# A change to a kernel

A Trainium2 kernel in raw Bass. Each change is traced through the code before it is run; then its result is given, and at the end why.

## The inputs

The reference program's inputs, by name, type and shape:

~~~text
L0_attn_a_x: float32 [4, 1024, 128]
L0_attn_a_Wk: float32 [128, 128]
L0_attn_a_Wq: float32 [128, 128]
L0_attn_a_Wv: float32 [128, 128]
L0_attn_a_Wo: float32 [128, 128]
L0_attn_a_bo: float32 [128]
L0_attn_a_kln_w: float32 [8]
L0_attn_a_kln_b: float32 [8]
L0_attn_a_qln_w: float32 [8]
L0_attn_a_qln_b: float32 [8]
L0_attn_b_ternary_factor_u: float32 [1024, 128]
L0_attn_b_ternary_factor_v: float32 [1024, 128]
L0_ffn_ln1_g: float32 [128]
L0_ffn_ln1_b: float32 [128]
L0_ffn_attn_w: float32 [128, 128]
L0_ffn_ln2_g: float32 [128]
L0_ffn_ln2_b: float32 [128]
L0_ffn_gate_w: float32 [8, 128]
L0_ffn_gate_proj: float32 [8, 512, 128]
L0_ffn_up_proj: float32 [8, 512, 128]
L0_ffn_down_proj: float32 [8, 128, 512]
~~~

## The kernel

This version passes the check below. Parts that the changes do not touch are left out, as marked.

~~~python
# ... lines 1 to 4 stand in the diff
F32R = mybir.dt.float32r
BF16 = mybir.dt.bfloat16
U32 = mybir.dt.uint32
I32 = mybir.dt.int32
ALU = mybir.AluOpType
ACT = mybir.ActivationFunctionType
AX = mybir.AxisListType
P = 128
BATCH, SEQ, DIM = 4, 1024, 128
TILES = SEQ // P
ALL = BATCH * TILES
HALF = 512
EPS = 1e-5
HEADS, HD = 16, 8
GROUP = 4
GROUPS = HEADS // GROUP
STACK = P // GROUP
# ... lines 22 to 24 left out
EXPERTS, INTER = 8, 512
BLOCKS = INTER // P
UNITS = EXPERTS * BLOCKS
GTOK = 4
TOP = 2
UNROLL = 8
HALVES = 2
HALF_NB = -(-(TOP * ALL // HALVES + EXPERTS - 1) // UNROLL) * UNROLL
NB = HALVES * HALF_NB
AHEAD = 6
# ... lines 35 to 39 left out
class Link:
    def __init__(self, eng, sem, base=0):
        self.eng, self.sem, self.base, self.n = eng, sem, base, 0
    def __call__(self, ins):
        self.n += 1
        ins.then_inc(self.sem, 1)
        self.eng.wait_ge(self.sem, self.base + self.n)
def row_moments(dve, link, stats, mean, spread, work, tiles, spread_twice=None):
# ... lines 48 to 50 left out
    link(dve.scalar_tensor_tensor(out=work, in0=work, scalar=0.25, in1=work, op0=ALU.mult, op1=ALU.mult))
    link(dve.tensor_tensor(spread, stats[:, 0:tiles, 2], stats[:, 0:tiles, 5], ALU.add))
    link(dve.scalar_tensor_tensor(out=spread, in0=spread, scalar=1.0 / DIM, in1=work, op0=ALU.mult, op1=ALU.add))
# ... lines 54 to 61 left out
def clear_semaphores(nc, sems):
    with nc.Block() as block:
        @block.gpsimd
        def _(pool):
            numbers = sorted(s.num for s in sems)
            while numbers:
# ... lines 68 to 70 left out
                pool.sem_clear(range(numbers[0], numbers[0] + n))
                del numbers[:n]
def setup_phase(nc, d, k):
    with ExitStack() as ctx, ExitStack() as phase:
        def sb(name, shape, dt=F32):
            return ctx.enter_context(nc.sbuf_tensor(name, shape, dt))
        sems = []
        def sem(name):
            sems.append(ctx.enter_context(nc.semaphore(name)))
            return sems[-1]
# ... lines 81 to 87 left out
        x_in, attn_in, small_in, vec_in, col_in = (
            sem(n) for n in ("x_in", "attn_in", "small_in", "vec_in", "col_in"))
        ident_zero, ident_done, consts_done, ones_done, ident16_done, vec_full, small_full, copied = (
            sem(n) for n in ("ident_zero", "ident_done", "consts_done", "ones_done", "ident16_done", "vec_full", "small_full", "copied"))
        below_ones, below_done, clear_zero, rows_counted, row_doubled = (
            sem(n) for n in ("below_ones", "below_done", "clear_zero", "rows_counted", "row_doubled"))
        centre, apart_zero, other_zero = (sem(n) for n in ("centre", "apart_zero", "other_zero"))
# ... lines 95 to 97 left out
        def _(sp):
# ... lines 99 to 108 left out
            sp.dma_start(small_raw[0:EXPERTS, 1, :], d["gate_w"]).then_inc(small_in, 16)
# ... lines 110 to 115 left out
        def _(act):
            act.wait_ge(small_full, 1)
            act.copy(k["attn_wT"][:, :], small_turned[:, 0:DIM])
            act.copy(k["gate_wT"][:, :], small_turned[:, DIM:DIM + EXPERTS]).then_inc(copied, 1)
        @block.gpsimd
        def _(pool):
# ... lines 122 to 139 left out
        def _(dve):
# ... lines 141 to 153 left out
            dve.tensor_reduce(head_sums[:, :], by_head, AX.X, ALU.add).then_inc(centre, 1)
# ... lines 155 to 159 left out
            dve.tensor_scalar(row_twice[:, :], row_numbers[:, 0:1], 2.0, None, ALU.mult).then_inc(row_doubled, 1)
# ... lines 161 to 166 left out
        def _(pe):
# ... lines 168 to 173 left out
            pe.transpose(small_turned[:, DIM:DIM + EXPERTS], small_raw[0:EXPERTS, 1, :],
                         k["ident"][0:EXPERTS, 0:EXPERTS]).then_inc(small_full, 1)
# ... lines 176 to 181 left out
def attention_phase(nc, d, k):
    RINGS = 6
    HALVES_OF = 2
    HALF_T = TILES // HALVES_OF
    SCORE_UNITS, MAX_UNITS = 38, 39
# ... lines 187 to 190 left out
    with ExitStack() as ctx, ExitStack() as phase:
        def sb(name, shape, dt=F32):
            return ctx.enter_context(nc.sbuf_tensor(name, shape, dt))
        sems = []
        def sem(name):
            sems.append(ctx.enter_context(nc.semaphore(name)))
            return sems[-1]
# ... lines 198 to 220 left out
        x_in, rows_clear, link_sem, var_ready, dev_ready, z_ready, stack_ready, shift_ready = (
            sem(n) for n in ("a_x_in", "a_rows_clear", "a_link", "a_var_ready", "a_dev_ready", "a_z_ready", "a_stack_ready", "a_shift_ready"))
        squares_ready, rstd_ready, scaled_done, affine_done, v_ready = (
            sem(n) for n in ("a_squares_ready", "a_rstd_ready", "a_scaled_done", "a_affine_done", "a_v_ready"))
        first_var, first_dev, rounded = sem("a_first_var"), sem("a_first_dev"), sem("a_rounded")
        unit_full, kept, weighed, o_free, k_spread = (sem(n) for n in ("a_unit_full", "a_kept", "a_weighed", "a_o_free", "a_k_spread"))
        unit_free = [sem(f"a_unit_free{i}") for i in range(RINGS)]
# ... lines 228 to 249 left out
        SCORES, MAXES = list(score_units()), list(max_units())
# ... lines 251 to 256 left out
        def sequence(g, prev, prep, follows):
            first_stack = 4 if g == GROUPS - 1 else 0
            begin, end, made = PLACE[first_stack + 4], 36, 0
            for i in range(SCORE_UNITS):
# ... lines 261 to 272 left out
                if follows and begin <= i <= end:
                    upto = -(-MAX_UNITS * (i - begin + 1) // (end - begin + 1))
# ... lines 275 to 340 left out
        def _(sp):
# ... lines 342 to 375 left out
        def _(pe):
# ... lines 377 to 397 left out
            def maxima_unit(u, G, g, n, stacks=()):
                qt, h, heads, k0, k1, masked, _ = MAXES[n]
# ... lines 400 to 511 left out
        def _(act):
# ... lines 513 to 603 left out
        def _(pool):
            def square(nb, a, heads=slice(0, HEADS)):
                one = qk[:, :, a, heads, :]
                pool.tensor_tensor(qk_sq[:, a, :, heads, :], one, one, ALU.mult).then_inc(squares_ready, 1)
            def affine(nb, a, heads=slice(0, HEADS)):
# ... lines 609 to 611 left out
                pool.tensor_tensor(one, one, qk_rstd[:, a, :, heads].unsqueeze(3).broadcast_to(rows), ALU.mult).then_inc(scaled_done, 1)
                for i in range(2):
                    w = k["ln_rows"][:, (2 * a + i) * HD:(2 * a + i + 1) * HD].unsqueeze(1).unsqueeze(1).broadcast_to(rows)
                    pool.wait_ge(scaled_done, 4 * nb + 2 * (1 - a) + i + 1)
                    pool.tensor_tensor(one, one, w, (ALU.mult, ALU.add)[i]).then_inc((scaled_done, affine_done)[i], 1)
# ... lines 617 to 629 left out
            def keep(u, G, j, made):
                u.wait_emptied(pool, made)
                pool.tensor_tensor(steps[:, j:j + 1], ones_column, ones_column, ALU.add)
                mine = prob[j % 2][:, :, j * P:(j + 1) * P]
# ... lines 634 to 678 left out
        def _(dve):
# ... lines 680 to 695 left out
            def square_sums(link, nb, heads=slice(0, HEADS)):
# ... lines 697 to 701 left out
                dve.tensor_scalar(var, var, 1.0 / HD, EPS, ALU.mult, ALU.add).then_inc(var_ready, 1)
            def head_rstd(nb, heads=slice(0, HEADS)):
                dve.wait_ge(dev_ready, 2 * nb + 2)
                dve.reciprocal(qk_rstd[:, :, :, heads], qk_dev[:, :, :, heads]).then_inc(rstd_ready, 1)
            def first_group(u, link):
# ... lines 707 to 718 left out
                dve.tensor_scalar(var, var, 1.0 / HD, EPS, ALU.mult, ALU.add).then_inc(first_var, 1)
# ... lines 720 to 742 left out
            def maxima_unit(u, n):
                qt, h, heads, k0, k1, _, part = MAXES[n]
# ... lines 745 to 748 left out
            def shift(u, link, g, n, made):
                u.wait_emptied(dve, made)
                mine, heads = slice(n * HALF_T, (n + 1) * HALF_T), slice(g * GROUP, (g + 1) * GROUP)
# ... lines 752 to 755 left out
                dve.scalar_tensor_tensor(out=lo.bitcast(F32R), in0=maxima[:, mine, :, 0], scalar=-1.0, in1=hi,
                                         op0=ALU.mult, op1=ALU.subtract).then_inc(shift_ready, 1)
            def normalise(u, link, g, n):
                src = u.next()
                u.wait_full(dve)
                mine = slice(n * HALF_T, (n + 1) * HALF_T)
                o = src[:, :].rearrange("p (t h s) -> p t h s", t=HALF_T, s=STACK)
                link(dve.reciprocal(o_den[:, mine, :], o[:, :, :, HD]))
                dve.tensor_tensor(o_tok[:, mine, g * GROUP:(g + 1) * GROUP, :], o[:, :, :, 0:HD],
                                  o_den[:, mine, :].unsqueeze(3).broadcast_to([P, HALF_T, GROUP, HD]), ALU.mult).then_inc(u.free(), 1)
            def add_out(u, link, b, n):
# ... lines 767 to 770 left out
                dve.tensor_tensor(proj[:, n * HALF_T:(n + 1) * HALF_T, :], o, bo, ALU.add).then_inc(u.free(), 1)
# ... lines 772 to 842 left out
def moe_phase(nc, d, k, name, first_time, out_dram=None):
    GROUPS_ALL = ALL // GTOK
    HALF_GROUPS = GROUPS_ALL // HALVES
    COLS = GTOK * DIM
    DOWNS = EXPERTS
    CHUNKS = 3 * EXPERTS
    RAWS = 12
    FACTOR_PARTS = CH * DIM // HALF
# ... lines 851 to 857 stand in the diff
            return ctx.enter_context(nc.sbuf_tensor(f"{name}_{n}", shape, dt))
        sems = []
        def sem(n):
            sems.append(ctx.enter_context(nc.semaphore(f"{name}_{n}")))
            return sems[-1]
        def pair(n):
            return [ctx.enter_context(nc.psum_tensor(f"{name}_{n}{i}", [P, HALF], F32)) for i in range(2)]
# ... lines 865 to 869 left out
        logits, pick, other, chosen = (sb(n, [P, ALL, EXPERTS]) for n in ("logits", "pick", "other", "chosen"))
        count0, count1, place = (sb(n, [P, HALF_TILES, EXPERTS]) for n in ("count0", "count1", "place"))
        rank = sb("rank", [P, EXPERTS])
        blocks_int = sb("blocks_int", [P, EXPERTS], U32)
        blocks, first0, first1 = (sb(n, [P, EXPERTS]) for n in ("blocks", "first0", "first1"))
        at_block = sb("at_block", [P, HALF_NB, EXPERTS])
# ... lines 876 to 878 left out
        best, second, first_at = (sb(n, [P, ALL]) for n in ("best", "second", "first_at"))
        ratio, share = k["ratio"], k["share"]
        raw = [k[n][:, i * HALF:(i + 1) * HALF] for n in ("uv", "uvT") for i in range(FACTOR_PARTS)]
        raw += [sb(f"raw{i}", [P, HALF])[:, :] for i in range(RAWS - len(raw))]
        w_hi, w_lo = ([sb(f"w_{part}{i}", [P, UNITS * P], F32R) for i in range(2)] for part in ("hi", "lo"))
        w_down = sb("w_down", [P, UNITS * DIM])
        t_rows = [sb(f"t_rows{i}", [P, ROW]) for i in range(UNROLL)]
        goes_to = [sb(f"goes_to{i}", [P, 1], U32) for i in range(UNROLL)]
        t32 = [sb(f"t32{i}", [P, P]) for i in range(2)]
        t_hi, t_lo = ([sb(f"{n}{i}", [P, P], F32R) for i in range(2)] for n in ("t_hi", "t_lo"))
        silu = [sb(f"silu{i}", [P, HALF]) for i in range(2)]
        inner = [sb(f"inner{i}", [P, HALF]) for i in range(2)]
        innerT = [sb(f"innerT{i}", [P, HALF]) for i in range(2)]
        y_rows = [sb(f"y_rows{i}", [P, DIM]) for i in range(RING)]
        sent_rows, back_rows = k["sent_rows", name], k["back_rows"]
        landing = [h[:, :], norm_all[:, :, :].rearrange("p t e -> p (t e)")]
        norm, normT = inner, silu
# ... lines 896 to 902 stand in the diff
        link_sem, stats_done, var_ready, dev_ready, scale_ready = (
            sem(n) for n in ("link", "stats_done", "var_ready", "dev_ready", "scale_ready"))
        y_done, norm_ready, turn_full, normT_ready, product_full, product_free = (
            sem(n) for n in ("y_done", "norm_ready", "turn_full", "normT_ready", "product_full", "product_free"))
        norm_kept, gap_ready, ratio_ready = (sem(n) for n in ("norm_kept", "gap_ready", "ratio_ready"))
        chosen_ready, counts_full, places_ready, table_ready, x_summed = (
            sem(n) for n in ("chosen_ready", "counts_full", "places_ready", "table_ready", "x_summed"))
        sent, scattered = (k[n, name] for n in ("sent", "scattered"))
        sems.extend(sent)
        if not first_time:
            sems.extend(scattered)
        loaded = [sem(f"loaded{i}") for i in range(UNROLL)]
        t_turned, t32_ready, goes_ready, t_hi_ready, t_lo_ready, gate_full, up_full, inner_turned, y_full, y_ready = (
            sem(n) for n in ("t_turned", "t32_ready", "goes_ready", "t_hi_ready", "t_lo_ready", "gate_full", "up_full",
                             "inner_turned", "y_full", "y_ready"))
        silu_ready, inner_ready, innerT_ready = (
            [sem(f"{n}{i}") for i in range(2)] for n in ("silu_ready", "inner_ready", "innerT_ready"))
        landed = [sem(f"landed{g}") for g in range(GROUPS_ALL)]
        first_added, token_done = sem("first_added"), sem("token_done")
        out_stored = sem("out_stored")
        factors_in, factors_scaled, factors_turned = (sem(n) for n in ("factors_in", "factors_scaled", "factors_turned"))
# ... lines 924 to 931 left out
        def beside(a, turn_no, g):
# ... lines 933 to 940 left out
        def tiles(a):
            return slice(a * HALF_TILES, (a + 1) * HALF_TILES)
        def half(b):
            it, i = b
            return it * (UNROLL // 2) + i // 2
        def number(b):
            it, i = b
            return it * UNROLL + i
        def ring(b):
            it, i = b
            return it * (UNROLL // RING) + i // RING
        def earlier(b, n):
            it, i = b
            return (it, i - n)
        @block.sync
        def _(sp):
            for c in range(CHUNKS):
                e, mat, _ = chunk(c)
# ... lines 959 to 961 left out
                    ins = sp.dma_start(raw[c % RAWS][:, :], d["down_proj"][e])
                else:
                    ins = sp.dma_start(raw[c % RAWS][:, :].rearrange("p (n h) -> p n h", h=DIM),
                                       d[("gate_proj", "up_proj")[mat]][e].rearrange("(n p) h -> p n h", p=P))
                ins.then_inc(raw_in[c % RAWS], 16)
            def load(n, a, slot):
# ... lines 968 to 973 stand in the diff
            def bring_back(a):
                sp.wait_ge(x_summed, GROUPS_ALL)
                for s in scattered:
                    sp.wait_ge(s, 16 * (a + 1) * (HALF_NB // RING))
                rows = back_rows[a][0:TOP * HALF_TILES * P, :].rearrange("(t p n) e -> p t n e", p=P, n=TOP)
                for g in range(HALF_GROUPS):
                    sp.dma_start(landing[a][:, g * TOP * COLS:(g + 1) * TOP * COLS].rearrange("p (t n e) -> p t n e", n=TOP, e=DIM),
                                 rows[:, g * GTOK:(g + 1) * GTOK, :, :]).then_inc(landed[a * HALF_GROUPS + g], 16)
            sp.wait_ge(sent[0], 16 * SENT)
            for n in range(UNROLL):
                load(n, 0, n)
            steps = NB // UNROLL
            crossing = HALF_STEPS - 1
# ... lines 987 to 993 stand in the diff
                    sp.dma_start(factors[rows], d[src].rearrange("(c r) z -> r c z", r=RANK)).then_inc(factors_in, 16)
            body(crossing, [0 if i + AHEAD < UNROLL else 1 for i in range(UNROLL)])
            body(crossing + 1, [1] * UNROLL)
            bring_back(0)
            with sp.Fori(crossing + 2, steps - 1) as it:
                body(it, [1] * UNROLL)
            body(steps - 1, [1 if i + AHEAD < UNROLL else None for i in range(UNROLL)])
            sp.wait_ge(goes_ready, NB - UNROLL + 1)
            load(HALF_NB, 1, 0)
# ... lines 1003 to 1010 left out
            if out_dram is not None:
# ... lines 1012 to 1014 left out
                sp.wait_ge(out_stored, 16 * GROUPS_ALL)
        @block.tensor
        def _(pe):
# ... lines 1018 to 1026 left out
            def head(a, turn_no):
                w = k[("attn_wT", "gate_wT")[turn_no]]
                cols = w.shape[1]
# ... lines 1030 to 1041 left out
                mine = groups(a)
                turn_group(mine[0])
                for i, g in enumerate(mine):
# ... lines 1045 to 1054 left out
                    for c in beside(a, turn_no, i):
                        turn_weight(c)
            def count(a):
                pe.wait_ge(chosen_ready, a + 1)
                flat = chosen[:, tiles(a), :].rearrange("p t e -> p (t e)")
                pe.matmul(tally[a][:, 0:FLAT], k["below"][:, :], flat, start=True, stop=True)
                pe.matmul(tally[a][:, FLAT:2 * FLAT], k["ones"][:, :], flat, start=True, stop=True)
                pe.matmul(tally[a][:, 2 * FLAT:2 * FLAT + P], k["ones"][:, :], k["below"][:, :], start=True, stop=True).then_inc(counts_full, 1)
            head(0, 0)
            head(0, 1)
            for c in range(DOWNS // 2):
                turn_weight(c)
            count(0)
            for c in range(DOWNS // 2, DOWNS):
                turn_weight(c)
            head(1, 0)
            head(1, 1)
# ... lines 1072 to 1078 stand in the diff
            def products(to, w, e, i):
                cols = ds(e * INTER, INTER)
                pe.matmul(to[:, :], t_lo[i][:, :], w_hi[w][:, cols], start=True, stop=False)
                pe.matmul(to[:, :], t_hi[i][:, :], w_hi[w][:, cols], start=False, stop=False)
                return pe.matmul(to[:, :], t_hi[i][:, :], w_lo[w][:, cols], start=False, stop=True)
            def turn_inner(b, fresh):
                p = b[1] % 2
# ... lines 1086 to 1102 left out
            def body(it, first):
                experts = {i: expert((it, i)) for i in ((0,) if first else (-3, 0))}
                for i in range(UNROLL):
                    b, p, e = (it, i), i % 2, experts[i]
                    if not (first and i < 2):
                        turn_inner(earlier(b, 2), first and i < 4)
                    if not (first and i < 3):
                        down(earlier(b, 3), experts[i - 3], first and i < 4)
                    pe.wait_ge(t32_ready, number(b) + 1)
                    turn_rows((it, i + 1))
                    pe.wait_ge(t_lo_ready, number(b) + 1)
                    if not (first and i < 2):
                        pe.wait_ge(silu_ready[p], half(b))
                    products(gate[p], 0, e, p).then_inc(gate_full, 1)
                    if not (first and i < 2):
                        pe.wait_ge(inner_ready[p], half(b))
                    products(up[p], 1, e, p).then_inc(up_full, 1)
                    if not first and i < 2:
                        experts[i - 2] = expert((it, i - 2))
                    if i + 1 < UNROLL:
# ... lines 1123 to 1129 stand in the diff
                turn_inner(earlier(end, n), False)
                down(earlier(end, n + 1), expert(earlier(end, n + 1)), False)
            down(earlier(end, 1), expert(earlier(end, 1)), False)
            if first_time:
                pe.wait_ge(factors_scaled, 1)
                for i in range(FACTOR_PARTS):
                    for j in range(HALF // DIM):
                        at = i * HALF + j * DIM
# ... lines 1138 to 1140 left out
        def _(act):
# ... lines 1142 to 1153 left out
            def weight_high(c):
                _, mat, cols = chunk(c)
                act.wait_ge(weight_full, c + 1)
                if mat == 2:
                    act.copy(w_down[:, cols], out[c % 2][:, :]).then_inc(down_taken, 1)
                else:
                    act.copy(w_hi[mat][:, cols], out[c % 2][:, :]).then_inc(weight_hi, 1)
            def head(a, turn_no):
# ... lines 1162 to 1164 left out
                mine = groups(a)
# ... lines 1166 to 1182 left out
            act.wait_ge(gap_ready, 1)
            act.activation(ratio[:, :], second[:, :], ACT.Exp).then_inc(ratio_ready, 1)
# ... lines 1185 to 1195 left out
            def body(it, first):
                for i in range(UNROLL):
                    b, p = (it, i), i % 2
                    high_rows((it, i + 1), first and i < 1)
                    act.wait_ge(gate_full, number(b) + 1)
                    if not (first and i < 2):
                        act.wait_ge(inner_ready[p], half(b))
                    act.activation(silu[p][:, :], gate[p][:, :], ACT.Silu).then_inc(silu_ready[p], 1)
                    if not (first and i < 1):
                        copy_turned(earlier(b, 1), first and i < 3)
# ... lines 1206 to 1215 left out
        def _(pool):
            pool.wait_ge(scale_ready, 1)
            for g in range(GROUPS_ALL):
                for t in range(GTOK):
                    at = g * GTOK + t
                    ins = pool.tensor_scalar(h[:, at * DIM:(at + 1) * DIM], k["x"][:, at * DIM:(at + 1) * DIM], mean[:, at:at + 1],
                                             rstd[:, at:at + 1], ALU.subtract, ALU.mult)
                ins.then_inc(y_done, 1)
            def send(a, j):
                t, n = a * HALF_TILES + j // TOP, j % TOP
                pool.indirect_dma_start(sent_rows[a][:, :], bass.IndirectOffsetOnAxis(ap=row_of[:, n, t:t + 1], axis=0),
                                        norm_all[:, t, :], None).then_inc(sent[a], 16)
            def scatter(n):
                pool.wait_ge(y_ready, n + 1)
                pool.indirect_dma_start(back_rows[n // HALF_NB][:, :], bass.IndirectOffsetOnAxis(ap=goes_to[n % UNROLL][:, :], axis=0),
                                        y_rows[n % RING][:, :], None).then_inc(scattered[n % RING], 16)
# ... lines 1232 to 1248 stand in the diff
        def _(dve):
            link = Link(dve, link_sem)
            for e in range(EXPERTS):
                ins = dve.memset(rank[:, e:e + 1], float(EXPERTS - e))
            link(ins)
            dve.memset(code_of[:, NB:NB + 1], 0.0)
# ... lines 1255 to 1261 left out
            def weight_low(c):
                e, mat, cols = chunk(c)
                dve.wait_ge(weight_hi, c - DOWNS + 1)
                dve.tensor_tensor(w_lo[mat][:, cols], out[c % 2][:, :], w_hi[mat][:, cols].bitcast(F32), ALU.subtract).then_inc(weight_free, 1)
            def first_head(a):
                for i, g in enumerate(groups(a)):
# ... lines 1268 to 1270 left out
                    mine = h[:, g * COLS:(g + 1) * COLS]
                    dve.tensor_tensor(mine, mine, up[g % 2][:, :], ALU.add).then_inc(product_free, 1)
# ... lines 1273 to 1280 left out
                row_moments(dve, link, k["stats"][:, tiles(a), :], mean2[:, :], spread2[:, :], work2[:, :], HALF_TILES).then_inc(var_ready, 1)
# ... lines 1282 to 1284 left out
            def second_head(a):
                for i, g in enumerate(groups(a)):
                    for t in range(GTOK):
                        at, mine = g * GTOK + t, i * GTOK + t
                        ins = dve.tensor_scalar(norm_all[:, at, 0:DIM], h[:, at * DIM:(at + 1) * DIM], mean2[:, mine:mine + 1],
                                                rstd2[:, mine:mine + 1], ALU.subtract, ALU.mult)
                    ins.then_inc(norm_kept, 1)
                for i, g in enumerate(groups(a)):
                    dve.wait_ge(product_full, step_of(a, 1, g) + 1)
                    dve.tensor_copy(flat_logits[:, g * GTOK * EXPERTS:(g + 1) * GTOK * EXPERTS],
                                    up[g % 2][:, 0:GTOK * EXPERTS]).then_inc(product_free, 1)
                    for c in beside(a, 1, i):
                        weight_low(c)
                dve.wait_ge(product_free, step_of(a, 1, g) + 1)
            def over_experts(column):
                return column.unsqueeze(2).broadcast_to([P, HALF_TILES, EXPERTS])
            def pick_first(dst, values, top, at):
                link(dve.tensor_reduce(top, values, AX.X, ALU.max))
                link(dve.tensor_tensor(dst, values, over_experts(top), ALU.is_equal))
                ranks = rank[:, :].unsqueeze(1).broadcast_to([P, HALF_TILES, EXPERTS])
# ... lines 1305 to 1352 stand in the diff
            dve.wait_ge(dev_ready, 1)
            link(dve.reciprocal(rstd[:, :], dev[:, :]))
            dve.scalar_tensor_tensor(out=away[:, :], in0=mean[:, :], scalar=-1.0, in1=rstd[:, ALL:2 * ALL],
                                     op0=ALU.mult, op1=ALU.mult).then_inc(scale_ready, 1)
# ... lines 1357 to 1369 stand in the diff
                if not fresh:
                    dve.wait_ge(t_lo_ready, number(b) - 1)
                dve.tensor_scalar(t32[p][:, :], t_turn[:, 0:P], k["ln_cols"][:, 2:3], k["ln_cols"][:, 3:4],
                                  ALU.mult, ALU.add).then_inc(t32_ready, 1)
                dve.scalar_tensor_tensor(out=goes_to[slot][:, :], in0=t_rows[slot][:, DIM + 1:DIM + 2], scalar=code_of[:, ds(number(b), 1)],
                                         in1=t_rows[slot][:, DIM:DIM + 1], op0=ALU.not_equal, op1=ALU.add).then_inc(goes_ready, 1)
                dve.wait_ge(t_hi_ready, number(b) + 1)
                dve.tensor_tensor(t_lo[p][:, :], t32[p][:, :], t_hi[p][:, :].bitcast(F32), ALU.subtract).then_inc(t_lo_ready, 1)
            def result(b, fresh):
# ... lines 1379 to 1381 left out
                dve.tensor_copy(y_rows[b[1] % RING][:, :], y_ps[:, 0:DIM]).then_inc(y_ready, 1)
            def add_choice(a, at, t, n):
                xs = k["x"][:, ds(t * DIM, DIM)]
                if n:
                    dve.wait_ge(first_added, t + 1)
                dve.scalar_tensor_tensor(out=xs, in0=landing[a][:, ds((TOP * at + n) * DIM, DIM)], scalar=(share, ratio)[n][:, ds(t, 1)],
                                         in1=xs, op0=ALU.mult, op1=ALU.add).then_inc((first_added, token_done)[n], 1)
# ... lines 1389 to 1398 stand in the diff
                        dve.wait_ge(inner_turned, number(b) - 1)
# ... lines 1400 to 1405 stand in the diff
                            for g in groups(0):
                                dve.wait_ge(landed[g], 16)
                        add_choice(0, t, t, i % 2)
# ... lines 1409 to 1415 stand in the diff
                body(it, False, True)
            for n in (2, 1):
                result((NB // UNROLL, -n), False)
            if first_time:
                dve.wait_ge(factors_in, 32)
                dve.tensor_scalar(k["uv"][:, :], k["uv"][:, :], MSG_SCALE, None, ALU.mult).then_inc(factors_scaled, 1)
# ... lines 1422 to 1429 left out
def message_phase(nc, k):
    PAIRS = TILES // 2
    SIDE = TILES // 2
    MOVES = 16
    CHANNELS = BATCH * CH
    LATE = ALL // HALVES
    GROUPS_LATE = (ALL - LATE) // GTOK
    ADDING = {(0, 0): 0, (0, 1): 1, (0, CH - 1): 2, (1, 0): 3}
    with ExitStack() as ctx, ExitStack() as phase:
        def sb(n, shape, dt=F32):
            return ctx.enter_context(nc.sbuf_tensor(f"m_{n}", shape, dt))
        sems = []
        def sem(n):
            sems.append(ctx.enter_context(nc.semaphore(f"m_{n}")))
            return sems[-1]
        def ps(n, width):
            return ctx.enter_context(nc.psum_tensor(f"m_{n}", [P, width], F32))
# ... lines 1447 to 1466 left out
        link_sem, var_ready, dev_ready, z_ready, z_full, zT_high, zT_ready = (
            sem(n) for n in ("link", "var_ready", "dev_ready", "z_ready", "z_full", "zT_high", "zT_ready"))
        w_high, w_ready, uv_full, uv_taken, lo_ready, tok_full, tok_taken = (
            sem(n) for n in ("w_high", "w_ready", "uv_full", "uv_taken", "lo_ready", "tok_full", "tok_taken"))
        f_full, sig_ready, p2_done, turn_ready, p1_done = (
            sem(n) for n in ("f_full", "sig_ready", "p2_done", "turn_ready", "p1_done"))
        v2_taken, v1_taken, fin_w_ready, fin_full, msg_added, msg_full, x_added = (
            sem(n) for n in ("v2_taken", "v1_taken", "fin_w_ready", "fin_full", "msg_added", "msg_full", "x_added"))
        factors_swapped, v2_high, v1_high, fin_copied, fin_high = (
            sem(n) for n in ("factors_swapped", "v2_high", "v1_high", "fin_copied", "fin_high"))
        first_added, token_done = sem("first_added"), sem("token_done")
        landed = [sem(f"landed{i}") for i in range(2)]
        scattered = k["scattered", "f1"]
        sems.extend(scattered)
        swapped = [sem(f"swapped{i}") for i in range(2)]
        shuffled = [sem(f"shuffled{g}") for g in range(2)]
# ... lines 1483 to 1498 left out
        def first(n):
# ... lines 1500 to 1505 left out
        def _(sp):
            for to, of in ((slice(0, RANK), slice(RANK, P)), (slice(RANK, P), slice(0, RANK))):
                sp.dma_start(swapped_uv[to, :], k["uv"][of, :]).then_inc(factors_swapped, 16)
            def swap(m, p):
# ... lines 1510 to 1512 left out
                sp.dma_start(dst[RANK:P, :, HALF:SEQ].bitcast(F32), src[0:RANK, :, HALF:SEQ].bitcast(F32)).then_inc(swapped[p], 16)
# ... lines 1514 to 1522 left out
            for s in scattered:
                sp.wait_ge(s, 16 * HALVES * (HALF_NB // RING))
            for g in range(2):
                bring_back(g)
            def body(b, c, n, p):
                if b == 0 and at(c, CH - 2):
                    sp.wait_ge(token_done, 2 * GTOK)
                    for g in range(2, GROUPS_LATE):
                        bring_back(g)
                sp.wait_ge(turn_ready, 8 * n + 4)
                shuffle(n, 0, range(2))
                if not final(n):
                    swap(n + 1, 1 - p)
                shuffle(n, 0, range(2, 4))
                sp.wait_ge(turn_ready, 8 * n + 8)
                shuffle(n, 1, range(4))
            channels(sp, body)
        @block.tensor
        def _(pe):
# ... lines 1542 to 1549 left out
            def factors(m, p, b, c):
# ... lines 1551 to 1553 left out
                for i in range(2):
                    if not (isinstance(m, int) and m < 3):
                        pe.wait_ge(msg_added, 2 * (m - 3) + i + 1)
                    cols = slice(i * HALF, (i + 1) * HALF)
                    pe.matmul(unit[i][:, :], w_lo[p][:, :], zT_hi[:, cols], start=True, stop=False)
                    pe.matmul(unit[i][:, :], w_hi[p][:, :], zT_hi[:, cols], start=False, stop=False)
                    pe.matmul(unit[i][:, :], w_hi[p][:, :], zT_lo[:, cols], start=False, stop=True).then_inc(uv_full, 1)
# ... lines 1561 to 1566 left out
            def forces(n, j, p):
# ... lines 1568 to 1571 left out
                for lhs, rhs, start, stop in ((0, 1, True, False), (1, 1, False, False), (1, 0, False, True)):
                    for h in range(2):
                        cols = slice(h * HALF, (h + 1) * HALF)
# ... lines 1575 to 1624 left out
            def body(b, c, n, p):
                forces(n, 0, p)
                if not first(n):
                    onto_targets(n - 1, 3, 1 - p)
                    onto_sources(n - 1, 0, 1 - p)
                forces(n, 1, p)
                onto_targets(n, 0, p)
                if not final(n):
                    factors(n + 1, 1 - p, b + (1 if at(c, CH - 1) else 0), (c + 1) % CH if isinstance(c, int) else c + 1)
                forces(n, 2, p)
                onto_targets(n, 1, p)
                if not first(n):
                    onto_sources(n - 1, 1, 1 - p)
                if at(c, 1) and b:
                    turn_message(b - 1)
                    pe.wait_ge(x_added, 2 * b)
                if not final(n):
                    by_token(n + 1)
                forces(n, 3, p)
                onto_targets(n, 2, p)
                if not first(n):
                    if final(n):
                        message(n - 1, msg_added, 2 * (n - 2) + 1)
                    else:
                        message(n - 1, tok_taken, 2 * (n + 1) + 1)
                if at(c, CH - 2) and b + 1 < BATCH:
                    turn_z(b + 1)
# ... lines 1652 to 1658 left out
        def _(act):
            def deviation(i):
                mine = slice(i * LATE, (i + 1) * LATE)
                act.wait_ge(var_ready, i + 1)
                act.activation(dev[:, mine], spread[:, mine], ACT.Sqrt).then_inc(dev_ready, 1)
# ... lines 1664 to 1668 left out
            def empty_factors(m, p):
                if not first(m):
                    act.wait_ge(lo_ready, m)
                for i in range(2):
                    cols = slice(i * HALF, (i + 1) * HALF)
                    act.wait_ge(uv_full, 2 * m + i + 1)
                    act.copy(uv32[:, cols], unit[i][:, :])
                    act.copy(own_hi[p][:, cols], unit[i][:, :]).then_inc(uv_taken, 1)
# ... lines 1677 to 1692 left out
            def high_sources(n, g):
                act.wait_ge(p1_done, 2 * n + g + 1)
                cols = slice(g * 2 * P, (g + 1) * 2 * P)
                act.copy(v1T_hi[:, cols], v1_ps[:, cols]).then_inc(v1_high, 1)
# ... lines 1697 to 1699 left out
            def body(b, c, n, p):
                if b == 1 and at(c, CH - 2):
                    deviation(1)
                sigmoids(n, 0)
                if not first(n):
                    high_targets(n - 1)
                    high_sources(n - 1, 0)
                sigmoids(n, 1)
                if not final(n):
                    empty_factors(n + 1, 1 - p)
                sigmoids(n, 2)
                if not first(n):
                    high_sources(n - 1, 1)
                if not final(n):
                    empty_tokens(n + 1, 1 - p)
                sigmoids(n, 3)
                if at(c, CH - 2) and b + 1 < BATCH:
                    high_z(b + 1)
# ... lines 1718 to 1722 left out
        def _(pool):
            def low_factors(m, p):
                pool.wait_ge(uv_taken, 2 * m + 2)
                pool.tensor_tensor(own_lo[p][:, :], uv32[:, :], own_hi[p][:, :].bitcast(F32), ALU.subtract).then_inc(lo_ready, 1)
            def message_weights(n, c):
# ... lines 1728 to 1732 left out
                pool.tensor_tensor(fin_hi[:, :, :], fin_w[:, :, :], k["ones"][:, :].unsqueeze(1).broadcast_to([P, 2, DIM]), ALU.mult).then_inc(fin_high, 1)
# ... lines 1734 to 1737 left out
            def body(b, c, n, p):
                if not first(n):
                    message_weights(n - 1, (c - 1) % CH if isinstance(c, int) else c - 1)
                if not final(n):
                    low_factors(n + 1, 1 - p)
# ... lines 1743 to 1745 left out
        def _(dve):
            flat_stats = k["stats"][:, :, :].rearrange("p t s -> p (t s)")
            link = Link(dve, link_sem)
            def moments(i):
                mine = slice(i * LATE, (i + 1) * LATE)
                row_moments(dve, link, k["stats"][:, mine, :], mean[:, mine], spread[:, mine], work[:, mine], LATE).then_inc(var_ready, 1)
            def scale(i):
                mine = slice(i * LATE, (i + 1) * LATE)
                dve.wait_ge(dev_ready, i + 1)
                link(dve.reciprocal(rstd[:, mine], dev[:, mine]))
            def add_experts(g, i):
                dve.wait_ge(landed[g % 2], 16 * (g // 2 + 1))
                done = g * GTOK + 2 * i
# ... lines 1759 to 1764 left out
                        dve.scalar_tensor_tensor(out=xs, in0=landing[g % 2][:, 2 * i + t, n, :], scalar=k[("share", "ratio")[n]][:, token:token + 1],
                                                 in1=xs, op0=ALU.mult, op1=ALU.add).then_inc((first_added, token_done)[n], 1)
# ... lines 1767 to 1805 left out
            def empty_sources(n, g):
                dve.wait_ge(v1_high, 2 * n + g + 1)
                cols = slice(g * 2 * P, (g + 1) * 2 * P)
                dve.tensor_tensor(v1T_lo[:, cols], v1_ps[:, cols], v1T_hi[:, cols].bitcast(F32), ALU.subtract).then_inc(v1_taken, 1)
            def add_message(n, fresh):
                for i in range(2):
                    mine = msgT[:, :].rearrange("p (q s a) -> p s q a", q=4, a=STACK)[:, i * SIDE:(i + 1) * SIDE, :, :]
# ... lines 1813 to 1832 left out
            def body(b, c, n, p):
                turn(n, 0, 0)
                if not first(n):
                    empty_targets(n - 1)
                turn(n, 0, 1)
                late = ADDING.get((b, c)) if isinstance(c, int) else None
                if late is not None:
                    add_experts(late, 0)
                if not first(n):
                    empty_sources(n - 1, 0)
                for s in range(2):
                    turn(n, 1, s)
                if not (at(c, CH - 2) or at(c, CH - 1)) or b + 1 < BATCH:
                    weights(n + 2, (c + 2) % CH if isinstance(c, int) else c + 2, p)
                if at(c, CH - 2) and b + 1 < BATCH:
                    normalise(b + 1)
                for s in range(2):
                    turn(n, 2, s)
                if not first(n):
                    empty_sources(n - 1, 1)
                if at(c, 1) and b:
                    add_to_x(b - 1)
                if late is not None:
                    done = add_experts(late, 1)
                    if late == GROUPS_LATE - 1:
                        link(done)
                        moments(1)
                for s in range(2):
                    turn(n, 3, s)
                if not first(n):
                    add_message(n - 1, at(c, 1))
                if at(c, CH - 2) and b + 1 < BATCH:
                    low_z(b + 1)
# ... lines 1866 to 1873 left out
def hybrid_kernel(nc, d, out):
# ... lines 1875 to 1880 left out
    with ExitStack() as whole:
        for name in ("f1", "f2"):
            k["sent", name] = [whole.enter_context(nc.semaphore(f"{name}_sent{i}")) for i in range(HALVES)]
            k["scattered", name] = [whole.enter_context(nc.semaphore(f"{name}_scattered{i}")) for i in range(RING)]
# ... lines 1885 to 1925 left out
~~~

## The check

Each version is built for the chip and then run in the instruction-level simulator with its race detector on. The run must end, and the outputs must be finite and agree with the reference within bounds. A version can fail by a data race, a semaphore race, a deadlock, NaN or inf, wrong values, a read of memory that it has not written, or a refusal by the build. The simulator fills memory that was never written with NaN and refuses most reads of bytes that still belong to an earlier tile. The race detector takes semaphore waits and drains, with what follows from them, as order. Queue order serves between TensorE's matmuls and transposes, except in the row-tile case below; on another engine it does not order a compute instruction's write after an earlier compute instruction's read, whatever the distance. It also counts as data races, when nothing orders them, two engines on one PSUM bank and 32-partition quadrant, reads included; two matmuls from different row tiles of one tiling mode into one bank and quadrant; and two Pool instructions in which different Q7 cores both read or both write the same 16 partitions, the cores being counted from each operand's start partition. A wait on an engine's compute instruction covers its earlier compute instructions. Most reads of SBUF or PSUM bytes last written under another tensor's name are refused, padding included.

## Change 1, to the kernel above

~~~diff
--- before.py
+++ after.py
@@ -1,4 +1,5 @@
 from contextlib import ExitStack
+from itertools import islice
 import concourse.bass as bass
 from concourse import mybir
 F32 = mybir.dt.float32
@@ -851,7 +852,8 @@
     HALF_TILES = ALL // HALVES
     FLAT = HALF_TILES * EXPERTS
     SENT = TOP * HALF_TILES
-    LEAD = 6
+    SENDING = range(7, 32)
+    STEPS_BESIDE = 4
     HALF_STEPS = HALF_NB // UNROLL
     with ExitStack() as ctx, ExitStack() as phase:
         def sb(n, shape, dt=F32):
@@ -896,7 +898,7 @@
         gate, up, out = pair("gate"), pair("up"), pair("out")
         inner_turn = out
         t_turn, y_ps = (ctx.enter_context(nc.psum_tensor(f"{name}_{n}", [P, HALF], F32)) for n in ("t_turn", "y_ps"))
-        tally = [t_turn, y_ps]
+        tally = [t_turn[:, :], y_ps[:, P:HALF]]
         raw_in = [sem(f"raw_in{i}") for i in range(RAWS)]
         weight_full, weight_hi, weight_free, down_taken = (
             sem(n) for n in ("weight_full", "weight_hi", "weight_free", "down_taken"))
@@ -968,6 +970,8 @@
                 sp.dma_start(t_rows[slot][:, :], sent_rows[a][ds((n - a * HALF_NB) * P, P), :]).then_inc(loaded[slot], 16)
             def body(it, fetches):
                 for i, fetched in enumerate(fetches):
+                    if fetched == 1 and i + AHEAD == UNROLL:
+                        sp.wait_ge(sent[1], 16 * SENT)
                     if fetched is not None:
                         sp.wait_ge(goes_ready, number((it, i + AHEAD - UNROLL)) + 1)
                         load(number((it, i + AHEAD)), fetched, (i + AHEAD) % UNROLL)
@@ -987,7 +991,6 @@
             body(0, [None if i + AHEAD < UNROLL else 0 for i in range(UNROLL)])
             with sp.Fori(1, crossing) as it:
                 body(it, [0] * UNROLL)
-            sp.wait_ge(sent[1], 16 * SENT)
             if first_time:
                 sp.wait_ge(weight_full, CHUNKS)
                 for rows, src in ((slice(0, RANK), "u"), (slice(RANK, P), "v")):
@@ -1072,7 +1075,7 @@
             count(1)
             pe.wait_ge(weight_free, CHUNKS - DOWNS)
             pe.wait_ge(down_taken, DOWNS)
-            pe.wait_ge(table_ready, HALVES)
+            pe.wait_ge(table_ready, 1)
             def turn_rows(b):
                 pe.wait_ge(loaded[b[1] % UNROLL], 16 * (b[0] + b[1] // UNROLL + 1))
                 pe.transpose(t_turn[:, 0:P], t_rows[b[1] % UNROLL][:, 0:DIM], k["ident"][:, :]).then_inc(t_turned, 1)
@@ -1123,7 +1126,10 @@
                         experts[i + 1] = expert((it, i + 1))
             turn_rows((0, 0))
             body(0, True)
-            with pe.Fori(1, NB // UNROLL) as it:
+            with pe.Fori(1, HALF_STEPS) as it:
+                body(it, False)
+            pe.wait_ge(table_ready, HALVES)
+            with pe.Fori(HALF_STEPS, NB // UNROLL) as it:
                 body(it, False)
             end = (NB // UNROLL, 0)
             for n in (2, 1):
@@ -1232,17 +1238,18 @@
             pool.wait_ge(places_ready, 1)
             for j in range(SENT):
                 send(0, j)
-            pool.wait_ge(places_ready, HALVES)
-            for j in range(LEAD):
-                send(1, j)
             pool.wait_ge(product_free, step_of(1, 0, GROUPS_ALL - 1) + 1)
             for n in range(HALF_NB):
                 scatter(n)
-                if LEAD + n < SENT:
-                    send(1, LEAD + n)
-                if n % 4 == 3 and n // 4 < GROUPS_ALL:
-                    cols = slice(n // 4 * COLS, (n // 4 + 1) * COLS)
+                if n < GROUPS_ALL:
+                    cols = slice(n * COLS, (n + 1) * COLS)
                     pool.tensor_tensor(k["x"][:, cols], k["x"][:, cols], h[:, cols], ALU.add).then_inc(x_summed, 1)
+                if n in SENDING:
+                    if n == SENDING[0]:
+                        pool.wait_ge(places_ready, HALVES)
+                    done, upto = (SENT * i // len(SENDING) for i in (n - SENDING[0], n - SENDING[0] + 1))
+                    for j in range(done, upto):
+                        send(1, j)
             for n in range(HALF_NB, NB):
                 scatter(n)
         @block.vector
@@ -1305,48 +1312,72 @@
                 link(dve.tensor_tensor(dst, dst, ranks, ALU.mult))
                 link(dve.tensor_reduce(at, dst, AX.X, ALU.max))
                 link(dve.tensor_tensor(dst, dst, over_experts(at), ALU.is_equal))
-            def route(a):
+            def choose(a):
                 mine = tiles(a)
                 values, ours, others = logits[:, mine, :], pick[:, mine, :], other[:, mine, :]
                 pick_first(ours, values, best[:, mine], norm_all[:, mine, DIM + 1])
                 link(dve.scalar_tensor_tensor(out=values, in0=ours, scalar=MASKED, in1=values, op0=ALU.mult, op1=ALU.add))
                 pick_first(others, values, second[:, mine], first_at[:, mine])
                 dve.tensor_tensor(chosen[:, mine, :], ours, others, ALU.add).then_inc(chosen_ready, 1)
+            def place_rows(a):
+                mine = tiles(a)
+                ours, others = pick[:, mine, :], other[:, mine, :]
                 dve.wait_ge(counts_full, a + 1)
                 earlier_rows, tile_counts = (tally[a][:, i * FLAT:(i + 1) * FLAT].rearrange("p (t e) -> p t e", e=EXPERTS) for i in range(2))
                 src, dst = count0, count1
                 link(dve.tensor_copy(src[:, :, :], tile_counts))
+                yield
                 reach = 1
                 while reach < HALF_TILES:
                     dve.tensor_copy(dst[:, 0:reach, :], src[:, 0:reach, :])
                     link(dve.tensor_tensor(dst[:, reach:, :], src[:, reach:, :], src[:, 0:HALF_TILES - reach, :], ALU.add))
+                    yield
                     src, dst, reach = dst, src, 2 * reach
                 counts = src
                 link(dve.tensor_scalar(blocks_int[:, :], counts[:, HALF_TILES - 1, :], float(P - 1), None, ALU.add))
+                yield
                 link(dve.tensor_scalar(blocks_int[:, :], blocks_int[:, :], P.bit_length() - 1, None, ALU.logical_shift_right))
+                yield
                 link(dve.tensor_copy(blocks[:, :], blocks_int[:, :]))
+                yield
                 link(dve.tensor_copy(first0[:, :], blocks[:, :]))
+                yield
                 f_src, f_dst, reach = first0, first1, 1
                 while reach < EXPERTS:
                     dve.tensor_copy(f_dst[:, 0:reach], f_src[:, 0:reach])
                     link(dve.tensor_tensor(f_dst[:, reach:], f_src[:, reach:], f_src[:, 0:EXPERTS - reach], ALU.add))
+                    yield
                     f_src, f_dst, reach = f_dst, f_src, 2 * reach
                 firsts = f_dst
                 link(dve.tensor_tensor(firsts[:, :], f_src[:, :], blocks[:, :], ALU.subtract))
+                yield
                 link(dve.tensor_tensor(place[:, :, :], counts[:, :, :], tile_counts, ALU.subtract))
+                yield
                 link(dve.tensor_tensor(place[:, :, :], place[:, :, :], earlier_rows, ALU.add))
+                yield
                 link(dve.scalar_tensor_tensor(out=place[:, :, :], in0=firsts[:, :].unsqueeze(1).broadcast_to([P, HALF_TILES, EXPERTS]),
                                               scalar=float(P), in1=place[:, :, :], op0=ALU.mult, op1=ALU.add))
+                yield
                 for n, one in enumerate((ours, others)):
                     link(dve.tensor_tensor(dst[:, :, :], one, place[:, :, :], ALU.mult))
+                    yield
                     link(dve.tensor_reduce(row_of32[:, n, mine], dst[:, :, :], AX.X, ALU.add))
+                    yield
                 dve.tensor_copy(row_of[:, :, mine], row_of32[:, :, mine]).then_inc(places_ready, 1)
+                yield
                 numbers = tally[a][:, 2 * FLAT:2 * FLAT + HALF_NB].unsqueeze(2).broadcast_to([P, HALF_NB, EXPERTS])
                 nbs = slice(a * HALF_NB, (a + 1) * HALF_NB)
                 link(dve.tensor_tensor(at_block[:, :, :], numbers, firsts[:, :].unsqueeze(1).broadcast_to([P, HALF_NB, EXPERTS]), ALU.is_ge))
+                yield
                 link(dve.tensor_reduce(expert_sum[:, nbs], at_block[:, :, :], AX.X, ALU.add))
+                yield
                 dve.tensor_scalar(code_of[:, nbs], expert_sum[:, nbs], -1.0, float(EXPERTS + 1), ALU.mult, ALU.add)
                 dve.tensor_scalar(expert_of[:, nbs], expert_sum[0:1, nbs], -1.0, None, ALU.add).then_inc(table_ready, 1)
+            def shares():
+                dve.wait_ge(ratio_ready, 1)
+                link(dve.tensor_scalar(share[:, :], ratio[:, :], 1.0, None, ALU.add))
+                link(dve.reciprocal(share[:, :], share[:, :]))
+                link(dve.tensor_tensor(ratio[:, :], ratio[:, :], share[:, :], ALU.mult))
             for a in range(HALVES):
                 dve.tensor_copy(norm_all[:, tiles(a), DIM], k["sent_to"][:, :])
             row_moments(dve, link, k["stats"], mean[:, :], spread[:, 0:ALL], work[:, :], ALL, spread[:, ALL:2 * ALL]).then_inc(var_ready, 1)
@@ -1357,13 +1388,12 @@
             for a in range(HALVES):
                 first_head(a)
                 second_head(a)
-                route(a)
+                choose(a)
+                if not a:
+                    for _ in place_rows(a):
+                        pass
             dve.tensor_tensor(second[:, :], second[:, :], best[:, :], ALU.subtract).then_inc(gap_ready, 1)
-            dve.wait_ge(table_ready, HALVES)
-            dve.wait_ge(ratio_ready, 1)
-            link(dve.tensor_scalar(share[:, :], ratio[:, :], 1.0, None, ALU.add))
-            link(dve.reciprocal(share[:, :], share[:, :]))
-            link(dve.tensor_tensor(ratio[:, :], ratio[:, :], share[:, :], ALU.mult))
+            dve.wait_ge(table_ready, 1)
             def rows_in(b, fresh):
                 p, slot = b[1] % 2, b[1] % UNROLL
                 dve.wait_ge(t_turned, number(b) + 1)
@@ -1389,10 +1419,12 @@
             def token_stats(t):
                 dve.wait_ge(token_done, t + 1)
                 stats_of(k["x"], t)
-            def body(it, first, adds=False):
+            def body(it, first, adds=False, beside=()):
                 for i in range(UNROLL):
                     b, p = (it, i), i % 2
                     rows_in((it, i + 1), first and i < 1)
+                    for _ in islice(beside, STEPS_BESIDE // 2):
+                        pass
                     dve.wait_ge(silu_ready[p], half(b) + 1)
                     dve.wait_ge(up_full, number(b) + 1)
                     if not (first and i < 2):
@@ -1400,6 +1432,8 @@
                     dve.tensor_tensor(inner[p][:, :], silu[p][:, :], up[p][:, :], ALU.mult).then_inc(inner_ready[p], 1)
                     if not (first and i < 2):
                         result(earlier(b, 2), first and i < RING + 2)
+                    for _ in islice(beside, STEPS_BESIDE - STEPS_BESIDE // 2):
+                        pass
                     if adds:
                         t = (it - HALF_STEPS - 1) * GTOK + i // 2
                         if i == 0:
@@ -1409,7 +1443,9 @@
                         if first_time and i % 2:
                             token_stats(t)
             rows_in((0, 0), True)
-            body(0, True)
+            body(0, True, beside=place_rows(1))
+            dve.wait_ge(table_ready, HALVES)
+            shares()
             with dve.Fori(1, HALF_STEPS + 1) as it:
                 body(it, False)
             with dve.Fori(HALF_STEPS + 1, NB // UNROLL) as it:
~~~

### Trace

1. Hunks in order.
- Import of `islice`.
- `LEAD` goes; `SENDING = range(7, 32)` and `STEPS_BESIDE = 4` come.
- `tally` becomes `[t_turn[:, :], y_ps[:, P:HALF]]`, so half 1's counts move to columns 128 to 511 of the y_ps bank.
- SP: the `sent[1]` wait moves into `body`, under `fetched == 1 and i + AHEAD == UNROLL`.
- PE: the first table wait drops to 1. The loop is split at HALF_STEPS, with `pe.wait_ge(table_ready, HALVES)` between the parts.
- Pool: the half 1 sends go among scatters 7 to 31, and the x additions go to n = 0 to 7.
- DVE: `route` is split into `choose` and the generator `place_rows`. `shares` becomes a function, and `body(0, True, beside=place_rows(1))` runs the generator among the blocks of step 0.

2. Constants. HALF_NB = ceil((32 + 7) / 8) * 8 = 40, NB = 80, HALF_STEPS = 5, HALF_TILES = 16, FLAT = 128, SENT = 32, GROUPS_ALL = 8. The count needs 2 * 128 + 128 = 384 columns, and `y_ps[:, P:HALF]` has 384. The slice fits exactly. `down` and `result` use `y_ps[:, 0:DIM]`, so no bytes overlap. A `start=True` matmul clears bits over the whole bank but not data, so the counts survive `down`.

3. SP. Does the moved wait still precede every load of half 1? At crossing = 4 the list is [0, 0, 1, 1, 1, 1, 1, 1]. At i = 2, 2 + 6 == 8 holds, so the wait comes before load 40. Later bodies repeat a wait already met. The last body has None at i = 2, and its i = 0 and 1 come afterwards. The wait needs Pool to finish n = 31, hence y_ready 32, that is blocks 0 to 31. Loads up to block 39 have been issued before it. No cycle arises.

4. Pool. `done, upto` run from 0 to 32 * 1 // 25 = 1 on the first trip (n = 7), 12 * 32 // 25 = 15 to 16 in the middle (n = 19), and 30 to 32 on the last (n = 31). All 32 sends are issued once. `places_ready` 2 is awaited at n = 7, after y_ready 8; DVE issues that increment in body(0) with no dependence on Pool's later work visible. The x additions end at n = 7, so x_summed reaches 8, earlier than before. The wait on `product_free` still precedes them.

5. PE tables. Step 0 to step 4 use `expert_of` 0 to 39 after table_ready 1. `experts[i + 1]` is taken only if i + 1 < UNROLL, so block 40 is read after the second wait. DVE raises table_ready to 2 in body(0), where PE waits for nothing from half 1. This closes.

6. DVE generator, counted by its resumptions.
- 1: the copy from `tile_counts` (PSUM). 2 to 5: reach 1, 2, 4, 8.
- 6, 7, 8, 9: blocks_int twice, blocks, first0. 10 to 12: reach 1, 2, 4. 13: firsts.
- 14: `place = counts - tile_counts` (PSUM). 15: `+ earlier_rows` (PSUM). 16: the multiply-add. 17 to 20: the two choices.
- 21: row_of. 22: `numbers` into at_block (PSUM). 23: expert_sum. 24: the tables, then the end.

Each block gets two resumptions after `rows_in` and two after `result`. Block i = 0 gets 1 to 4, i = 3 gets 13 and 14 before its inner product and 15 and 16 after `result`, and i = 5 gets 21 to 24. It ends in time for the wait on table_ready.

7. Do the PSUM reads of numbers 1, 14, 15 and 22 meet a PE write in the same bank? The bank is y_ps, and `down` writes it on every block. Number 1 runs in DVE's i = 0, before inner 0 is written. `down` of block 0 depends on inner 0, through turn_inner and innerT, so number 1 is ordered before it.

8. Number 14, at DVE i = 3. It follows `rows_in((0, 4))`, which waits for t_turned 5. PE issued `turn_rows(4)` at its i = 3, after `down` of block 0, so that write is over. The next PE write to the bank is `down(earlier(b, 3))` at PE i = 4, for block 1. What can hold it?
- PE's i = 3 tail: t_lo_ready 4, from DVE's rows_in of block 3. Then `silu_ready[1]` >= half(3) = 1 and `inner_ready[1]` >= 1, which is block 1's inner.
- PE i = 4: turn_inner of block 2 needs inner 2, written in DVE's i = 2. `down` of block 1 needs its innerT, from Act, and y_ps emptied of block 0, which is y_ready 1 from `result` in DVE's i = 2.
- `pe.wait_ge(t32_ready, number(b) + 1)` for block 4 comes after `down`, and rows_in(4) precedes number 14 in any case.

All these DVE increments come before number 14. The next DVE increments after it are inner_ready of block 3 and y_ready 2. y_ready 2 itself needs `down` of block 1, so `down` cannot be waiting for it.

9. The opposite order, `down` of block 1 before number 14: DVE waits for y_full 2 only in `result` of block 1, after number 14. So number 14, a DVE read of y_ps columns 256 to 383, and the matmul into y_ps columns 0 to 127 are ordered neither way. They share one bank and all four quadrants. The lines of `down` and `turn_inner` are left out; only an extra wait on inner 3 there would order the pair, and nothing printed suggests one.

10. The same for number 15, after `result` of block 1. `down` of block 2, at PE i = 5, needs inner 3 through turn_inner(3) and y_ready 2, both given before number 15. Even an extra wait on inner 3 leaves it open. Number 22, at DVE i = 5 before inner 5, stands likewise beside `down` of block 3 at PE i = 6, which needs y_ready 3 and inner 4, both already given. Three exposed reads, then. The Trainium skill's PSUM page says different columns of a bank give no protection between two engines.

11. Other places. `shares()` waits for ratio_ready; Act's Exp needs gap_ready, raised before body(0). `share` is first used in step HALF_STEPS + 1. code_of 40 to 79 is written before the table_ready 2 wait and read later. `places_ready` on row_of covers the sends. SBUF does not grow. The operand types are those of the old `route`. No further fault is seen.

12. Weighing. Space, counts and semaphore progress close. The bank sharing does not: counts that used to be consumed before any `down` are now read between `down` matmuls of blocks 1 to 3, with no semaphore keeping PE off the bank. The race detector should report a PSUM bank conflict between VectorE and TensorE on y_ps. The numbers themselves would probably be right, since the columns are disjoint, so nothing else is expected earlier. The forecast is a data race.

Verdict before the run: it fails with a data race (chance of passing: 6 in 100).

### Result

The version failed with a data race.

~~~text
PsumBankConflict: PSUM bank conflict (core 0): DVE READ(f1_y_ps) and the earlier PE WRITE(f1_y_ps) both use PSUM bank 7, partitions 0-31, and nothing orders them: the earlier instruction is PE instruction #3740 and engine DVE is only synchronized with PE instructions through #3726.
Prior Instruction I-10604 :  PE Matmult out=[dt.float32@f1_y_ps_set:[[512, 128], [1, 128]]] in=[dt.float32@f1_w_down_set:R[PE_tmp_10602][[4096, 128], [1, 128]], dt.float32@f1_innerT1_set+384:[[512, 128], [1, 128]]] start_tensor_calc=False stop_tensor_calc=True tile_size=(128, 128) tile_position=(0, 0)  update:S[f1_y_full]++1
Current Instruction I-13540 : DVE TensorTensor wait:S[f1_link]>=80 out=[dt.float32@f1_place_set:[[128, 128], [1, 128]]] in=[dt.float32@f1_count0_set:[[128, 128], [1, 128]], dt.float32@f1_y_ps_set+256:[[512, 128], [1, 128]]] op=AluOpType.subtract  update:S[f1_link]++1
~~~

## Trying a fix

Steps 8 and 9 found it: I-13540, reading `f1_y_ps` at +256, is number 14; I-10604, reading `f1_innerT1`, is block 1's `down`. All reads of half 1's counts, step 10's numbers 15 and 22 included, must precede inner 0, as number 1's does.

~~~diff
--- before.py
+++ after.py
@@ -1327,4 +1327,7 @@
                 src, dst = count0, count1
                 link(dve.tensor_copy(src[:, :, :], tile_counts))
+                link(dve.tensor_tensor(place[:, :, :], earlier_rows, src[:, :, :], ALU.subtract))
+                numbers = tally[a][:, 2 * FLAT:2 * FLAT + HALF_NB].unsqueeze(2).broadcast_to([P, HALF_NB, EXPERTS])
+                link(dve.tensor_copy(at_block[:, :, :], numbers))
                 yield
                 reach = 1
@@ -1352,7 +1355,5 @@
                 link(dve.tensor_tensor(firsts[:, :], f_src[:, :], blocks[:, :], ALU.subtract))
                 yield
-                link(dve.tensor_tensor(place[:, :, :], counts[:, :, :], tile_counts, ALU.subtract))
-                yield
-                link(dve.tensor_tensor(place[:, :, :], place[:, :, :], earlier_rows, ALU.add))
+                link(dve.tensor_tensor(place[:, :, :], place[:, :, :], counts[:, :, :], ALU.add))
                 yield
                 link(dve.scalar_tensor_tensor(out=place[:, :, :], in0=firsts[:, :].unsqueeze(1).broadcast_to([P, HALF_TILES, EXPERTS]),
@@ -1366,7 +1367,6 @@
                 dve.tensor_copy(row_of[:, :, mine], row_of32[:, :, mine]).then_inc(places_ready, 1)
                 yield
-                numbers = tally[a][:, 2 * FLAT:2 * FLAT + HALF_NB].unsqueeze(2).broadcast_to([P, HALF_NB, EXPERTS])
                 nbs = slice(a * HALF_NB, (a + 1) * HALF_NB)
-                link(dve.tensor_tensor(at_block[:, :, :], numbers, firsts[:, :].unsqueeze(1).broadcast_to([P, HALF_NB, EXPERTS]), ALU.is_ge))
+                link(dve.tensor_tensor(at_block[:, :, :], at_block[:, :, :], firsts[:, :].unsqueeze(1).broadcast_to([P, HALF_NB, EXPERTS]), ALU.is_ge))
                 yield
                 link(dve.tensor_reduce(expert_sum[:, nbs], at_block[:, :, :], AX.X, ALU.add))
~~~

All PSUM reads now fall in the first resumption, before `inner_ready` of block 0, on which `down` of block 0 likely depends through its left-out waits. `place` and `at_block` hold the values, so SBUF does not grow, and half 0's uses of both are closed by `link`. The sums are small integers, exact in any order. The generator has 23 resumptions and still ends at i = 5. A fault hidden behind the conflict is the remaining risk, judged small. Chance of passing: 88 in 100.

The patched version passed the check.

The run confirms that no reported conflict is left on half 1's counts; each hunk was not tested alone, and the patched version was not run on a chip. It cures the fault: numbers 14, 15 and 22 no longer read PSUM. The cause's "must precede inner 0" is too strong: a semaphore holding PE would also do. The forecast guessed at left-out waits, and said so. No spreading among blocks is given up except that of the reads.

## Why change 1 failed

The Trainium skill's PSUM page decides it: two engines on one bank and quadrant need order, whatever the columns. Before the change `route(1)` ended with the tables, and `pe.wait_ge(table_ready, HALVES)` held PE until then; the lowered wait removed that, and the generator moved three of the reads past inner 0. The page measured TensorE writes against VectorE reads there as an error with wrong data, disjoint columns included, so an overlap on a chip does harm.

The trace in hindsight. Steps 8 and 9 decided it: they name the very pair, and step 6's placing of number 14 before inner 3, on which they rest, holds.

The text of `down` and most of `turn_inner` and `result` is left out; the last line of `result` is printed and reads `y_ps[:, 0:DIM]`. Steps 2 and 9 took the output columns of `down` and the absence of a further wait from likelihood, and the message settles both for this pair. Step 10's numbers 15 and 22 are not named by the run. For a chip, step 12's "probably be right, since the columns are disjoint" does not hold: the measured collisions include disjoint columns.

To carry over. When a change moves an engine's accesses to PSUM, or lowers a wait that kept another engine off the bank, check the order of the two engines by bank and quadrant, reads included; giving the data its own columns does not separate them.
